# A change to a kernel

A Trainium2 kernel in Tile for eight cores. Each change is traced through the code before it is run; then its result is given, and at the end why.

## The inputs

From the reference program:

~~~python
kernel_name = 'mk_adj_ffn_d1_adj_r2_9b5b9e'
~~~

The reference program's inputs, by name, type and shape, before any split over the cores:

~~~text
x: bfloat16 [64, 128, 256]
adj: bfloat16 [128, 128]
L0_gnn_w3_w: bfloat16 [256, 512]
L0_gnn_w3_b: bfloat16 [256]
L0_gnn_u3_w: bfloat16 [256, 256]
L0_gnn_u3_b: bfloat16 [256]
L0_gnn_w4_w: bfloat16 [256, 512]
L0_gnn_w4_b: bfloat16 [256]
L0_gnn_w5_w: bfloat16 [256, 512]
L0_gnn_w5_b: bfloat16 [256]
L0_gnn_u5_w: bfloat16 [256, 256]
L0_gnn_u5_b: bfloat16 [256]
L0_ffn_W_fc1: bfloat16 [512, 256]
L0_ffn_b_fc1: bfloat16 [512]
L0_ffn_W_in: bfloat16 [2048, 512]
L0_ffn_conv_w: bfloat16 [1024, 4]
L0_ffn_conv_b: bfloat16 [1024]
L0_ffn_W_xproj: bfloat16 [64, 1024]
L0_ffn_W_dt: bfloat16 [1024, 32]
L0_ffn_b_dt: bfloat16 [1024]
L0_ffn_A_log: bfloat16 [1024, 16]
L0_ffn_D: bfloat16 [1024]
L0_ffn_W_out: bfloat16 [512, 1024]
L0_ffn_W_fc2: bfloat16 [256, 512]
L0_ffn_b_fc2: bfloat16 [256]
~~~

## The kernel

This version passes the check below. Lines that stand in the diff are not repeated here, as marked.

~~~python
import concourse.bass as bass
import concourse.tile as tile
from concourse import mybir
dt = mybir.dt
ALU = mybir.AluOpType
AF = mybir.ActivationFunctionType
AX = mybir.AxisListType
BF, F32, F16 = dt.bfloat16, dt.float32, dt.float16
NB, T, D = 8, 128, 256
DM, DI, S, R = 512, 1024, 16, 32
NC_ = 8
TC = 8
# ... lines 13 to 20 stand in the diff
def kernel(tc, ins, outs):
    nc = tc.nc
    V, A, G, PE, SY = nc.vector, nc.scalar, nc.gpsimd, nc.tensor, nc.sync
    x_d = ins["x"]
    out_d = outs[0]
# ... lines 26 to 38 stand in the diff
        Dcol = cp.tile([128, NC_], F32, name="Dcol")
        xr = cp.tile([128, 8, D], BF, name="xr")
        xr_d = dp.tile([T, NB, D], BF, name="xr_d")
        dl_d = dp.tile([NC_, 128, TOK], BF, name="dl_d")
        du_d = dp.tile([NC_, TOK, 128], BF, name="du_d")
        bc_d = dp.tile([2 * S, TOK], BF, name="bc_d")
# ... lines 45 to 335 stand in the diff
                eng = V if t in (3, 7) else G
# ... lines 337 to 343 stand in the diff
                    do = g * 8 + i
                    PE.matmul(ps[:, i, :], lhsT=Ast[:, i, g, :, :].rearrange("p s c -> p (s c)"),
                              rhs=dr_sb[:, i, j * CT:j * CT + CT], start=True, stop=True)
                A.activation(da[j][:, :, g * 8:g * 8 + 8].rearrange("p t d -> p d t"), ps[:], AF.Exp)
        def rec(j):
            for t in range(TC):
                if j == 0 and t == 0:
                    continue
                for hb in range(2):
                    b0 = t * NB + hb * 4
                    hp = xt[j][:, b0 - NB:b0 - NB + 4, :] if t else xt[j - 1][:, CT - NB + hb * 4:CT - NB + hb * 4 + 4, :]
                    m = mp.tile([128, 4, 128], BF, name="m%d" % hb)
                    V.tensor_tensor(m[:], da[j][:, b0:b0 + 4, :], hp, ALU.mult)
                    V.tensor_tensor(xt[j][:, b0:b0 + 4, :], m[:], xt[j][:, b0:b0 + 4, :], ALU.add)
        yg = {}
        def yout(j):
            cst = mp.tile([128, CT, 8], BF, name="cst")
            G.tensor_tensor(cst[:], Crep[:, j * CT:j * CT + CT].unsqueeze(2).to_broadcast([128, CT, 8]),
                            m8[:].unsqueeze(1).to_broadcast([128, CT, 8]), ALU.mult)
            ps = py.tile([128, CT, 8], F32, name="yps")
            for k in range(CT):
                PE.matmul(ps[:, k, :], lhsT=xt[j][:, k, :], rhs=cst[:, k, :], start=True, stop=True)
            if j % 2 == 0:
                yg[j // 2] = mp.tile([128, NC_, 128], BF, name="yg")
            y = yg[j // 2][:, :, (j % 2) * CT:(j % 2) * CT + CT]
            sl = slice(j * CT, j * CT + CT)
            V.tensor_tensor(y, ps[:].rearrange("p t c -> p c t"), u_sb[:, :, sl], ALU.add)
            V.tensor_tensor(y, y, sz_sb[:, :, sl], ALU.mult)
# ... lines 372 to 378 stand in the diff
            with tc.collective(replica_groups=[list(range(8))], shared_outs=[ev[:]], sems=1) as cc:
                (recv,) = cc.sems
# ... lines 381 to 387 stand in the diff
        mkx(0)
        for j in range(NCH):
            if j + 2 < NCH:
                load(j + 2)
            if j + 1 < NCH:
                mka(j + 1)
                mkx(j + 1)
            rec(j)
            yout(j)
            if j % 2 == 1:
                fin(j // 2)
~~~

## The check

Each version is built for the chip and then run in the instruction-level simulator with its race detector on. The run must end, and the outputs must be finite and agree with the reference within bounds. A version can fail by a data race, a semaphore race, a deadlock, NaN or inf, wrong values, a read of memory that it has not written, or a refusal by the build. The simulator fills memory that was never written with NaN and refuses most reads of bytes that still belong to an earlier tile. Tile gives a tile its slot at its first write; tiles of one tag take their slots in the order in which the code first writes them, while other ready work may be reordered; a deadlock over slots is found when the kernel is built. The race detector takes semaphore waits and drains, with what follows from them, as order. Queue order serves between TensorE's matmuls and transposes, except in the row-tile case below; on another engine it does not order a compute instruction's write after an earlier compute instruction's read, whatever the distance. It also counts as data races, when nothing orders them, two engines on one PSUM bank and 32-partition quadrant, reads included; two matmuls from different row tiles of one tiling mode into one bank and quadrant; and two Pool instructions in which different Q7 cores both read or both write the same 16 partitions, the cores being counted from each operand's start partition. A wait on an engine's compute instruction covers its earlier compute instructions. Most reads of SBUF or PSUM bytes last written under another tensor's name are refused, padding included.

## Change 1, to the kernel above

~~~diff
--- before.py
+++ after.py
@@ -13,8 +13,10 @@
 NCH = T // TC
 CT = TC * NB
 TOK = T * NB
+PE_CONV = (1, 2, 4, 5, 7)
 def input_shard_spec():
-    return {"x": (("core_a", "core_b", "hbm"), None, None)}
+    m = ("core_a", "core_b", "hbm")
+    return {"x": (m, None, None), "L0_ffn_W_in": (m, None), "L0_ffn_W_out": (None, m)}
 def dram_ap(src, offset, dims):
     a = src[:] if not isinstance(src, bass.AP) else src
     return bass.AP(a.tensor, a.offset + offset, dims)
@@ -26,13 +28,15 @@
     import contextlib
     with contextlib.ExitStack() as es:
         cp = es.enter_context(tc.tile_pool(name="cp", bufs=1))
+        xp = es.enter_context(tc.tile_pool(name="xp", bufs=3))
+        ap_ = es.enter_context(tc.tile_pool(name="ap", bufs=2))
         dp = es.enter_context(tc.tile_pool(name="dp", bufs=1, space=bass.MemoryType.DRAM))
         ident = cp.tile([128, 128], BF, name="ident")
         G.memset(ident[:], 1.0)
         G.affine_select(out=ident[:], in_=ident[:], compare_op=ALU.is_equal, fill=0.0, base=0,
                         pattern=[[-1, 128]], channel_multiplier=1)
         Ast = cp.tile([128, 8, 16, S, 8], BF, name="Ast")
-        Wco = cp.tile([128, NC_, D], BF, name="Wco")
+        Wco = cp.tile([128, NC_, D + 2], BF, name="Wco")
         Brep = cp.tile([128, TOK, 2], BF, name="Brep")
         Crep = cp.tile([128, TOK], BF, name="Crep")
         m8 = cp.tile([128, 8], BF, name="m8")
@@ -45,291 +49,350 @@
         m8f = cp.tile([128, 8], F32, name="m8f")
         V.tensor_reduce(out=m8f[:], in_=ident[:].rearrange("p (s c) -> p c s", c=8), axis=AX.X, op=ALU.add)
         V.tensor_copy(m8[:], m8f[:])
+        NH = 2
+        HB = NB // NH
+        HW = HB * 128
         with contextlib.ExitStack() as fs:
             fp = fs.enter_context(tc.tile_pool(name="fp", bufs=1))
+            w2p = fs.enter_context(tc.tile_pool(name="w2p", bufs=3))
             pm = fs.enter_context(tc.tile_pool(name="pm", bufs=3, space=bass.MemoryType.PSUM))
             pt = fs.enter_context(tc.tile_pool(name="pt", bufs=2, space=bass.MemoryType.PSUM))
-            gs = contextlib.ExitStack()
-            gp = gs.enter_context(tc.tile_pool(name="gp", bufs=1))
-            wk = gs.enter_context(tc.tile_pool(name="wk", bufs=2))
-            x_sb = gp.tile([128, NB, D], BF, name="x_sb")
-            SY.dma_start(out=x_sb[:], in_=x_d[:, :, :].rearrange("b n d -> n b d"))
-            adj_sb = gp.tile([128, 128], BF, name="adj_sb")
+            K = 1024
+            gA = ap_.tile([128, 8 * K], BF, name="gA", tag="da")
+            gB = ap_.tile([128, 8 * K], BF, name="gB", tag="da")
+            gC = xp.tile([128, 8 * K], BF, name="gC", tag="xt")
+            gD = cp.tile([128, 8 * K], BF, name="gD", tag="big_z")
+            gE = cp.tile([128, 8 * K], BF, name="gE", tag="big_u")
+            def vw(t, off, *shape):
+                n = 1
+                for v in shape:
+                    n *= v
+                v = t[:, off:off + n]
+                if len(shape) == 2:
+                    v = v.rearrange("p (a b) -> p a b", b=shape[1])
+                elif len(shape) == 3:
+                    v = v.rearrange("p (a b c) -> p a b c", b=shape[1], c=shape[2])
+                return v
+            x_sb = vw(gC, 0, NB, D)
+            xsrc = x_d[:, :, :].rearrange("b n d -> n b d")
+            for hf in range(2):
+                SY.dma_start(out=x_sb[:, hf * 4:hf * 4 + 4, :], in_=xsrc[:, hf * 4:hf * 4 + 4, :])
+            adj_sb = fp.tile([128, 128], BF, name="adj_sb")
             A.dma_start(out=adj_sb[:], in_=ins["adj"][:, :])
             w_nat = {}
-            for k in ("w3", "w4", "w5"):
-                w_nat[k] = gp.tile([128, 2, 2 * D], BF, name="nat_" + k)
-                A.dma_start(out=w_nat[k][:], in_=ins["L0_gnn_%s_w" % k][:, :].rearrange("(c p) i -> p c i", p=128))
-            for k in ("u3", "u5"):
-                w_nat[k] = gp.tile([128, 2, D], BF, name="nat_" + k)
-                A.dma_start(out=w_nat[k][:], in_=ins["L0_gnn_%s_w" % k][:, :].rearrange("(c p) i -> p c i", p=128))
-            vecs = gp.tile([128, 5, 2], BF, name="vecs")
+            w_nat["u3"] = vw(gC, 2 * K, 2, D)
+            w_nat["u5"] = vw(gC, 2 * K + 512, 2, D)
+            for i, k in enumerate(("w4", "w3", "w5")):
+                w_nat[k] = vw(gC, 3 * K + i * K, 2, 2 * D)
+            for k in ("u3", "w4", "w3", "w5", "u5"):
+                A.dma_start(out=w_nat[k], in_=ins["L0_gnn_%s_w" % k][:, :].rearrange("(c p) i -> p c i", p=128))
+            vecs = fp.tile([128, 5, 2], BF, name="vecs")
             for i, k in enumerate(("w3", "u3", "w4", "w5", "u5")):
                 SY.dma_start(out=vecs[:, i, :], in_=ins["L0_gnn_%s_b" % k].rearrange("(c p) -> p c", p=128))
-            mv = fp.tile([128, 3, NC_], BF, name="mv")
-            for i, k in enumerate(("conv_b", "b_dt", "D")):
-                SY.dma_start(out=mv[:, i, :], in_=ins["L0_ffn_" + k].rearrange("(c p) -> p c", p=128))
-            cw = fp.tile([128, NC_, 4], BF, name="cw")
-            SY.dma_start(out=cw[:], in_=ins["L0_ffn_conv_w"].rearrange("(c p) k -> p c k", p=128))
-            b1 = fp.tile([128, 4], BF, name="b1")
-            SY.dma_start(out=b1[:], in_=ins["L0_ffn_b_fc1"].rearrange("(c p) -> p c", p=128))
-            b2r = fp.tile([128, D], BF, name="b2r")
-            SY.dma_start(out=b2r[:], in_=dram_ap(ins["L0_ffn_b_fc2"], 0, [[0, 128], [1, D]]))
-            Wi = cp.tile([128, 16, DM], BF, name="Wi", tag="big_u")
-            SY.dma_start(out=Wi[:], in_=ins["L0_ffn_W_in"].rearrange("(c p) m -> p c m", p=128))
-            W1 = fp.tile([128, 4, D], BF, name="W1")
-            SY.dma_start(out=W1[:], in_=ins["L0_ffn_W_fc1"].rearrange("(c p) i -> p c i", p=128))
-            Wx = fp.tile([64, DI], BF, name="Wx")
-            SY.dma_start(out=Wx[:], in_=ins["L0_ffn_W_xproj"][:, :])
-            Wd = fp.tile([128, NC_, R], BF, name="Wd")
-            SY.dma_start(out=Wd[:], in_=ins["L0_ffn_W_dt"].rearrange("(c p) r -> p c r", p=128))
-            Wo = fp.tile([128, 4, DI], BF, name="Wo")
-            SY.dma_start(out=Wo[:], in_=ins["L0_ffn_W_out"].rearrange("(c p) d -> p c d", p=128))
-            W2 = fp.tile([128, 2, DM], BF, name="W2")
-            SY.dma_start(out=W2[:], in_=ins["L0_ffn_W_fc2"].rearrange("(c p) m -> p c m", p=128))
             Al = fp.tile([128, 8, S], BF, name="Al")
             al_src = ins["L0_ffn_A_log"]
             for q in range(16):
                 SY.dma_start(out=Al[8 * q:8 * q + 8, :, :],
                              in_=dram_ap(al_src, q * 8 * S, [[128 * S, 8], [S, 8], [1, S]]))
-            gb = fp.tile([128, 3, 2], F32, name="gb")
-            V.tensor_tensor(gb[:, 0, :], vecs[:, 0, :], vecs[:, 1, :], ALU.add)
-            V.tensor_tensor(gb[:, 1, :], vecs[:, 2, :], vecs[:, 1, :], ALU.add)
-            V.tensor_scalar(gb[:, 0:2, :], gb[:, 0:2, :], 0.5, None, ALU.mult)
-            V.tensor_tensor(gb[:, 2, :], vecs[:, 3, :], vecs[:, 4, :], ALU.add)
-            mvf = fp.tile([128, 3, NC_], F32, name="mvf")
-            V.tensor_copy(mvf[:], mv[:])
-            V.tensor_copy(Dcol[:], mv[:, 2, :])
-            cwf = fp.tile([128, NC_, 4], F32, name="cwf")
-            V.tensor_copy(cwf[:], cw[:])
+            W1 = vw(gD, 0, 4, D)
+            SY.dma_start(out=W1, in_=ins["L0_ffn_W_fc1"].rearrange("(c p) i -> p c i", p=128))
+            Wi = vw(gD, K, 2, DM)
+            SY.dma_start(out=Wi, in_=ins["L0_ffn_W_in"].rearrange("(c p) m -> p c m", p=128))
+            Wo = vw(gD, 3 * K, 4, 128)
+            SY.dma_start(out=Wo, in_=ins["L0_ffn_W_out"].rearrange("(c p) d -> p c d", p=128))
+            W2 = vw(gD, 3 * K + 512, 2, DM)
+            SY.dma_start(out=W2, in_=ins["L0_ffn_W_fc2"].rearrange("(c p) m -> p c m", p=128))
+            Wx = vw(gD, 5 * K + 512, K)
+            SY.dma_start(out=Wx[0:64, :], in_=ins["L0_ffn_W_xproj"][:, :])
+            Wd = vw(gD, 6 * K + 512, NC_, R)
+            SY.dma_start(out=Wd, in_=ins["L0_ffn_W_dt"].rearrange("(c p) r -> p c r", p=128))
+            b1 = fp.tile([128, 4], BF, name="b1")
+            SY.dma_start(out=b1[:], in_=ins["L0_ffn_b_fc1"].rearrange("(c p) -> p c", p=128))
+            cw = fp.tile([128, NC_, 4], BF, name="cw")
+            SY.dma_start(out=cw[:], in_=ins["L0_ffn_conv_w"].rearrange("(c p) k -> p c k", p=128))
+            mv = fp.tile([128, 3, NC_], BF, name="mv")
+            for i, k in enumerate(("conv_b", "b_dt", "D")):
+                SY.dma_start(out=mv[:, i, :], in_=ins["L0_ffn_" + k].rearrange("(c p) -> p c", p=128))
+            b2r = fp.tile([128, D], BF, name="b2r")
+            SY.dma_start(out=b2r[:], in_=dram_ap(ins["L0_ffn_b_fc2"], 0, [[0, 128], [1, D]]))
+            eps = fp.tile([128, 1], F32, name="eps")
+            V.memset(eps[:], 1e-5)
             def tposes(blocks, evac):
-                ps = pt.tile([128, 1024], BF, name="tps")
+                ps = pt.tile([128, 1024], BF, name="tps", tag="tps")
                 off = 0
                 for b in blocks:
                     k, m = b.shape[0], b.shape[1]
                     PE.transpose(ps[0:m, off:off + k], b, ident[0:k, 0:k])
                     off += k
                 evac(ps)
-            adjT = gp.tile([128, 128], BF, name="adjT")
+            lnst = {}
+            def layernorm(src, dst, tag, bs):
+                if tag not in lnst:
+                    lnst[tag] = (fp.tile([128, NB, 6], F32, name="st" + tag), fp.tile([128, NB, 2], F32, name="mvv" + tag),
+                                 fp.tile([128, NB], F32, name="rs" + tag))
+                st, mvv, rs = lnst[tag]
+                for b in bs:
+                    V.bn_stats(st[:, b, :], src[:, b, :])
+                for b in bs:
+                    V.bn_aggr(mvv[:, b, :], st[:, b, :])
+                sl = slice(bs[0], bs[-1] + 1)
+                A.activation(rs[:, sl], mvv[:, sl, 1], AF.Sqrt, bias=eps[:])
+                V.reciprocal(rs[:, sl], rs[:, sl])
+                for b in bs:
+                    V.tensor_scalar(dst[:, b, :], src[:, b, :], mvv[:, b, 0:1], rs[:, b:b + 1], ALU.subtract, ALU.mult)
+            hTs = [vw(gA, 0, 2, TOK), vw(gA, 2 * K, 2, TOK)]
+            hks = [vw(gA, 4 * K, NB, D), vw(gA, 6 * K, NB, D)]
+            adjT = fp.tile([128, 128], BF, name="adjT")
             tposes([adj_sb[:]], lambda ps: V.tensor_copy(adjT[:], ps[:, 0:128]))
+            for hf in range(2):
+                bs = list(range(hf * 4, hf * 4 + 4))
+                layernorm(x_sb, hks[0], "a", bs)
+                tposes([hks[0][:, b, 128 * dc:128 * dc + 128] for dc in range(2) for b in bs],
+                       lambda ps, hf=hf: V.tensor_copy(hTs[0][:, :, hf * HW:hf * HW + HW],
+                                                       ps[:].rearrange("p (a b) -> p a b", a=2)))
             GT = {}
-            for k in ("w3", "w4", "w5", "u3", "u5"):
+            for i, k in enumerate(("u3", "w4", "w3", "w5", "u5")):
+                f = w_nat[k]
                 if k[0] == "w":
-                    f = w_nat[k]
-                    V.tensor_tensor(f[:, :, 0:D], w_nat[k][:, :, 0:D], w_nat[k][:, :, D:2 * D], ALU.add)
-                else:
-                    f = w_nat[k]
-                t_ = gp.tile([128, 2, D], BF, name="T_" + k)
+                    G.tensor_tensor(f[:, :, 0:D], f[:, :, 0:D], f[:, :, D:2 * D], ALU.add)
+                t_ = vw(gE, i * 512, 2, D)
                 bl = [f[:, oc, 128 * ic:128 * ic + 128] for ic in range(2) for oc in range(2)]
                 if k == "u5":
-                    tposes(bl, lambda ps, t_=t_: A.activation(t_[:].rearrange("p a b -> p (a b)"), ps[:, 0:512], AF.Copy, scale=0.5))
+                    tposes(bl, lambda ps, t_=t_: A.activation(t_, ps[:, 0:512].rearrange("p (a b) -> p a b", a=2), AF.Copy, scale=0.5))
                 else:
-                    tposes(bl, lambda ps, t_=t_: A.copy(t_[:].rearrange("p a b -> p (a b)"), ps[:, 0:512]))
+                    tposes(bl, lambda ps, t_=t_: A.copy(t_, ps[:, 0:512].rearrange("p (a b) -> p a b", a=2)))
                 GT[k] = t_
-            eps = fp.tile([128, 1], F32, name="eps")
-            V.memset(eps[:], 1e-5)
-            def layernorm(src, dst, tag):
-                st = fp.tile([128, NB, 6], F32, name="st" + tag)
-                mvv = fp.tile([128, NB, 2], F32, name="mvv" + tag)
-                rs = fp.tile([128, NB], F32, name="rs" + tag)
-                for b in range(NB):
-                    V.bn_stats(st[:, b, :], src[:, b, :])
-                for b in range(NB):
-                    V.bn_aggr(mvv[:, b, :], st[:, b, :])
-                A.activation(rs[:], mvv[:, :, 1], AF.Sqrt, bias=eps[:])
-                V.reciprocal(rs[:], rs[:])
-                for b in range(NB):
-                    V.tensor_scalar(dst[:, b, :], src[:, b, :], mvv[:, b, 0:1], rs[:, b:b + 1], ALU.subtract, ALU.mult)
-            h_tok = wk.tile([128, NB, D], BF, name="h_tokn")
-            layernorm(x_sb, h_tok, "a")
-            hT = wk.tile([128, 2, TOK], BF, name="hTn")
-            for dc in range(2):
-                tposes([h_tok[:, b, 128 * dc:128 * dc + 128] for b in range(NB)],
-                       lambda ps, dc=dc: V.tensor_copy(hT[:, dc, :], ps[:]))
-            NH = 2
-            HB = NB // NH
-            HW = HB * 128
+            gb = fp.tile([128, 3, 2], F32, name="gb")
+            V.tensor_tensor(gb[:, 0, :], vecs[:, 0, :], vecs[:, 1, :], ALU.add)
+            V.tensor_tensor(gb[:, 1, :], vecs[:, 2, :], vecs[:, 1, :], ALU.add)
+            V.tensor_scalar(gb[:, 0:2, :], gb[:, 0:2, :], 0.5, None, ALU.mult)
+            V.tensor_tensor(gb[:, 2, :], vecs[:, 3, :], vecs[:, 4, :], ALU.add)
+            Ar = fp.tile([128, 8, S], F32, name="Ar")
+            Arb = fp.tile([128, 8, S], BF, name="Arb")
+            mine = fp.tile([128, 2, 2, 128], BF, name="mine")
+            mineb = fp.tile([128, 2 + D], BF, name="mineb")
+            evW = fp.tile([128, 8, 4, 128], BF, name="evW")
+            evB = Wco
+            WxT = fp.tile([128, NC_, 64], BF, name="WxT")
+            WdT = fp.tile([R, DI], BF, name="WdT")
+            dg = fp.tile([128, len(PE_CONV), 4, 128], BF, name="dg")
+            mvf = fp.tile([128, 3, NC_], F32, name="mvf")
+            cwf = fp.tile([128, NC_, 4], F32, name="cwf")
+            bc = fp.tile([128, 16], F32, name="bc")
+            def prep():
+                WiT = vw(gD, 2 * K, 4, 256)
+                tposes([Wi[:, e, 128 * mc:128 * mc + 128] for mc in range(4) for e in range(2)],
+                       lambda ps: A.copy(WiT, ps[:].rearrange("p (a b) -> p a b", a=4)))
+                W2T = vw(gD, 4 * K + 512, 4, D)
+                tposes([W2[:, oc, 128 * mc:128 * mc + 128] for mc in range(4) for oc in range(2)],
+                       lambda ps: A.copy(W2T, ps[:].rearrange("p (a b) -> p a b", a=4)))
+                ps = pm.tile([128, 2, 512], F32, name="mm", tag="mm")
+                for ic in range(2):
+                    for mc in range(4):
+                        PE.matmul(ps[:, 0, ic * 256:ic * 256 + 256], lhsT=W1[:, mc, 128 * ic:128 * ic + 128], rhs=WiT[:, mc, :],
+                                  start=mc == 0, stop=mc == 3)
+                A.copy(mine[:].rearrange("p a b c -> p (a b c)"), ps[:, 0, :])
+                for e in range(2):
+                    for mc in range(4):
+                        PE.matmul(ps[:, 1, 256 + e:257 + e], lhsT=WiT[:, mc, e * 128:e * 128 + 128], rhs=b1[:, mc:mc + 1],
+                                  start=mc == 0, stop=mc == 3)
+                for mc in range(4):
+                    PE.matmul(ps[:, 1, 0:256], lhsT=Wo[:, mc, :], rhs=W2T[:, mc, :], start=mc == 0, stop=mc == 3)
+                A.copy(mineb[:], ps[:, 1, 0:258])
+                with tc.collective(replica_groups=[list(range(8))], shared_outs=[evW[:], evB[:]], sems=2) as cc:
+                    ra, rb = cc.sems
+                    cc.remote_dma_broadcast_einops(evW[:].rearrange("p r a b -> p r (a b)"), mine[:].rearrange("p a b c -> p (a b c)"),
+                                                   remote_sem=ra, repeat="R p f -> S p R f")
+                    cc.remote_dma_broadcast_einops(evB[:], mineb[:], remote_sem=rb, repeat="R p f -> S p R f")
+                    cc.wait_inc(ra, 16, acquire=[evW[:]])
+                    cc.wait_inc(rb, 16, acquire=[evB[:]])
+                G.tensor_copy(bc[:].rearrange("p (r e) -> p r e", e=2), evB[:, :, D:D + 2])
+                tposes([Wx[0:64, 128 * c:128 * c + 128] for c in range(NC_)],
+                       lambda ps: A.copy(WxT[:].rearrange("p a b -> p (a b)"), ps[:, 0:512]))
+                tposes([Wd[:, c, :] for c in range(NC_)], lambda ps: A.copy(WdT[:], ps[0:R, :]))
+                V.tensor_copy(mvf[:], mv[:])
+                V.tensor_copy(Dcol[:], mv[:, 2, :])
+                V.tensor_copy(cwf[:], cw[:])
+                for i, c in enumerate(PE_CONV):
+                    for k in range(4):
+                        V.tensor_scalar(dg[:, i, k, :], ident[:], cwf[:, c, k:k + 1], None, ALU.mult)
+            def prep_a():
+                A.activation(Ar[:], Al[:], AF.Exp)
+                V.tensor_scalar(Arb[:], Ar[:], -1.0, None, ALU.mult)
+                for j in range(8):
+                    G.tensor_tensor(Ast[:, j, :, :, :],
+                                    Arb[:, j, :].unsqueeze(1).unsqueeze(3).to_broadcast([128, 16, S, 8]),
+                                    ident[:].rearrange("p (q c) -> p q c", c=8).unsqueeze(2).to_broadcast([128, 16, S, 8]),
+                                    ALU.mult)
+            x1 = cp.tile([128, NB, D], F32, name="x1", tag="big_d")
+            xn = vw(gE, 5 * 512, NB, D)
+            x1b = vw(gB, 0, NB, D)
+            xT = fp.tile([128, 2, T, NB], BF, name="xT")
+            prep_a()
             for it in range(3):
-                hTn = wk.tile([128, 2, TOK], BF, name="hTn")
-                h_tokn = wk.tile([128, NB, D], BF, name="h_tokn")
+                hT, h_tok = hTs[it % 2], hks[it % 2]
+                hTn, h_tokn = hTs[(it + 1) % 2], hks[(it + 1) % 2]
                 for hf in range(NH):
                     sl = slice(hf * HW, hf * HW + HW)
-                    aps = pm.tile([128, 2, HW], F32, name="mm")
+                    o0 = hf * 4 * K
+                    pss = {}
+                    def gate_h(k):
+                        ps = pm.tile([128, 2, HW], F32, name="mm", tag="mm")
+                        for oc in range(2):
+                            os_ = slice(oc * 128, oc * 128 + 128)
+                            PE.matmul(ps[:, oc, :], lhsT=GT["u3"][:, 0, os_], rhs=hT[:, 0, sl], start=True, stop=False)
+                            PE.matmul(ps[:, oc, :], lhsT=GT["u3"][:, 1, os_], rhs=hT[:, 1, sl], start=False, stop=False)
+                        pss[k] = ps
+                    aps = pm.tile([128, 2, HW], F32, name="mm", tag="mm")
                     for dc in range(2):
                         for bb in range(HB):
                             b = hf * HB + bb
                             PE.matmul(aps[:, dc, bb * 128:bb * 128 + 128], lhsT=h_tok[:, b, 128 * dc:128 * dc + 128],
                                       rhs=adjT[:], start=True, stop=True)
-                    aT = wk.tile([128, 2, HW], BF, name="aT")
+                    aT = vw(gB, o0, 2, HW)
                     V.tensor_copy(aT[:, 0, :], aps[:, 0, :])
                     A.copy(aT[:, 1, :], aps[:, 1, :])
-                    gates = []
+                    gts = {}
                     for gi, k in enumerate(("w4", "w3")):
-                        ps = pm.tile([128, 2, HW], F32, name="mm")
+                        gate_h(k)
+                        ps = pss[k]
                         for oc in range(2):
                             os_ = slice(oc * 128, oc * 128 + 128)
-                            PE.matmul(ps[:, oc, :], lhsT=GT["u3"][:, 0, os_], rhs=hT[:, 0, sl], start=True, stop=False)
-                            PE.matmul(ps[:, oc, :], lhsT=GT["u3"][:, 1, os_], rhs=hT[:, 1, sl], start=False, stop=False)
                             PE.matmul(ps[:, oc, :], lhsT=GT[k][:, 0, os_], rhs=aT[:, 0, :], start=False, stop=False)
                             PE.matmul(ps[:, oc, :], lhsT=GT[k][:, 1, os_], rhs=aT[:, 1, :], start=False, stop=True)
-                        g = wk.tile([128, 2, HW], BF, name="gate_" + k)
+                        g = vw(gB, o0 + K + gi * K, 2, HW)
                         for oc in range(2):
                             A.activation(g[:, oc, :], ps[:, oc, :], AF.Tanh, bias=gb[:, 1 - gi, oc:oc + 1], scale=0.5)
-                        gates.append(g)
-                    tr, tz = gates
-                    rh = wk.tile([128, 2, HW], BF, name="rh")
-                    V.scalar_tensor_tensor(rh[:], tr[:], 1.0, hT[:, :, sl], ALU.add, ALU.mult)
-                    ps = pm.tile([128, 2, HW], F32, name="mm")
+                            if k == "w4":
+                                V.tensor_scalar(g[:, oc, :], g[:, oc, :], 1.0, None, ALU.add)
+                                V.tensor_tensor(g[:, oc, :], g[:, oc, :], hT[:, oc, sl], ALU.mult)
+                            else:
+                                V.tensor_scalar(g[:, oc, :], g[:, oc, :], 1.0, 0.5, ALU.add, ALU.mult)
+                        gts[k] = g
+                    rh, zz = gts["w4"], gts["w3"]
+                    ps = pm.tile([128, 2, HW], F32, name="mm", tag="mm")
+                    hv = vw(gB, o0 + 3 * K, 2, HW)
                     for oc in range(2):
                         os_ = slice(oc * 128, oc * 128 + 128)
                         PE.matmul(ps[:, oc, :], lhsT=GT["w5"][:, 0, os_], rhs=aT[:, 0, :], start=True, stop=False)
                         PE.matmul(ps[:, oc, :], lhsT=GT["w5"][:, 1, os_], rhs=aT[:, 1, :], start=False, stop=False)
+                    for oc in range(2):
+                        os_ = slice(oc * 128, oc * 128 + 128)
                         PE.matmul(ps[:, oc, :], lhsT=GT["u5"][:, 0, os_], rhs=rh[:, 0, :], start=False, stop=False)
                         PE.matmul(ps[:, oc, :], lhsT=GT["u5"][:, 1, os_], rhs=rh[:, 1, :], start=False, stop=True)
-                    hv = wk.tile([128, 2, HW], BF, name="hv")
                     for oc in range(2):
                         A.activation(hv[:, oc, :], ps[:, oc, :], AF.Tanh, bias=gb[:, 2, oc:oc + 1])
-                    V.tensor_tensor(hv[:], hv[:], hT[:, :, sl], ALU.subtract)
-                    V.scalar_tensor_tensor(hv[:], tz[:], 1.0, hv[:], ALU.add, ALU.mult)
-                    V.scalar_tensor_tensor(hTn[:, :, sl], hv[:], 0.5, hT[:, :, sl], ALU.mult, ALU.add)
+                        V.tensor_tensor(hv[:, oc, :], hv[:, oc, :], hT[:, oc, sl], ALU.subtract)
+                        V.tensor_tensor(hv[:, oc, :], hv[:, oc, :], zz[:, oc, :], ALU.mult)
+                        V.tensor_tensor(hTn[:, oc, sl], hv[:, oc, :], hT[:, oc, sl], ALU.add)
                     def ev(ps, hf=hf, h_tokn=h_tokn):
                         A.copy(h_tokn[:, hf * HB:hf * HB + HB, :].rearrange("p b d -> p (b d)"), ps[:])
+                    def evx(ps, hf=hf):
+                        V.tensor_tensor(x1[:, hf * HB:hf * HB + HB, :].rearrange("p b d -> p (b d)"), ps[:],
+                                        x_sb[:, hf * HB:hf * HB + HB, :].rearrange("p b d -> p (b d)"), ALU.add)
                     tposes([hTn[:, dc, (hf * HB + bb) * 128:(hf * HB + bb) * 128 + 128]
-                            for bb in range(HB) for dc in range(2)], ev)
-                hT, h_tok = hTn, h_tokn
-            x1 = cp.tile([128, NB, D], F32, name="x1", tag="big_d")
-            V.tensor_tensor(x1[:], h_tok[:], x_sb[:], ALU.add)
-            x1b = gp.tile([128, NB, D], BF, name="x1b")
-            G.tensor_tensor(x1b[:], x1[:], b2r[:].unsqueeze(1).to_broadcast([128, NB, D]), ALU.add)
-            SY.dma_start(out=xr_d[:], in_=x1b[:])
+                            for bb in range(HB) for dc in range(2)], ev if it < 2 else evx)
+                    if it == 2:
+                        bs = list(range(hf * HB, hf * HB + HB))
+                        layernorm(x1, xn, "b", bs)
+                        tposes([xn[:, b, 128 * ic:128 * ic + 128] for ic in range(2) for b in bs],
+                               lambda ps, hf=hf: V.tensor_copy(
+                                   xT[:, :, :, hf * HB:hf * HB + HB].rearrange("p i t b -> p i b t"),
+                                   ps[:].rearrange("p (i b t) -> p i b t", i=2, b=HB)))
+                if it == 0:
+                    prep()
+            for hf in range(2):
+                bs = slice(hf * HB, hf * HB + HB)
+                G.tensor_tensor(x1b[:, bs, :], x1[:, bs, :], b2r[:].unsqueeze(1).to_broadcast([128, HB, D]), ALU.add)
+            SY.dma_start(out=xr_d[:], in_=x1b)
             SY.dma_start(out=xr[:], in_=xr_d[:].rearrange("(j t) b d -> (t b) j d", t=16))
-            xn = gp.tile([128, NB, D], BF, name="xn")
-            layernorm(x1, xn, "b")
-            xT = fp.tile([128, 2, T, NB], BF, name="xT")
-            for ic in range(2):
-                tposes([xn[:, b, 128 * ic:128 * ic + 128] for b in range(NB)],
-                       lambda ps, ic=ic: V.tensor_copy(xT[:, ic, :, :], ps[:].rearrange("p (b t) -> p t b", b=NB)))
-            gs.close()
-            d3 = fs.enter_context(tc.tile_pool(name="d3", bufs=1))
-            d3w = fs.enter_context(tc.tile_pool(name="d3w", bufs=2))
-            WiT = cp.tile([128, 4, 2 * DI], BF, name="WiT", tag="big_z")
-            for mc in range(4):
-                for eh in range(2):
-                    tposes([Wi[:, eh * 8 + e, 128 * mc:128 * mc + 128] for e in range(8)],
-                           lambda ps, mc=mc, eh=eh: A.copy(WiT[:, mc, eh * 1024:eh * 1024 + 1024], ps[:]))
-            WcT = fp.tile([128, 2, 2 * DI], BF, name="WcT")
-            for ic in range(2):
-                for eq in range(2):
-                    ps = pm.tile([128, 2, 512], F32, name="mm")
-                    for h2 in range(2):
-                        e0 = eq * 1024 + h2 * 512
-                        for mc in range(4):
-                            PE.matmul(ps[:, h2, :], lhsT=W1[:, mc, 128 * ic:128 * ic + 128], rhs=WiT[:, mc, e0:e0 + 512],
-                                      start=mc == 0, stop=mc == 3)
-                    V.tensor_copy(WcT[:, ic, eq * 1024:eq * 1024 + 1024], ps[:].rearrange("p a b -> p (a b)"))
-            bcp = pm.tile([128, 2, 512], F32, name="mm")
-            for e in range(16):
-                for mc in range(4):
-                    PE.matmul(bcp[:, 0, e:e + 1], lhsT=WiT[:, mc, e * 128:e * 128 + 128], rhs=b1[:, mc:mc + 1],
-                              start=mc == 0, stop=mc == 3)
-            bc = fp.tile([128, 16], F32, name="bc")
-            V.tensor_copy(bc[:], bcp[:, 0, 0:16])
-            WxT = fp.tile([128, NC_, 64], BF, name="WxT")
-            tposes([Wx[:, 128 * c:128 * c + 128] for c in range(NC_)],
-                   lambda ps: V.tensor_copy(WxT[:].rearrange("p a b -> p (a b)"), ps[:, 0:512]))
-            WdT = fp.tile([R, DI], BF, name="WdT")
-            tposes([Wd[:, c, :] for c in range(NC_)], lambda ps: V.tensor_copy(WdT[:], ps[0:R, :]))
-            W2T = fp.tile([128, 4, D], BF, name="W2T")
-            tposes([W2[:, oc, 128 * mc:128 * mc + 128] for mc in range(4) for oc in range(2)],
-                   lambda ps: V.tensor_copy(W2T[:].rearrange("p a b -> p (a b)"), ps[:]))
-            for c2 in range(2):
-                ps = pm.tile([128, 4, D], F32, name="mm")
-                for cc in range(4):
-                    c = c2 * 4 + cc
-                    for mc in range(4):
-                        PE.matmul(ps[:, cc, :], lhsT=Wo[:, mc, 128 * c:128 * c + 128], rhs=W2T[:, mc, :],
-                                  start=mc == 0, stop=mc == 3)
-                V.tensor_copy(Wco[:, c2 * 4:c2 * 4 + 4, :], ps[:])
-            Ar = fp.tile([128, 8, S], F32, name="Ar")
-            A.activation(Ar[:], Al[:], AF.Exp)
-            Arb = fp.tile([128, 8, S], BF, name="Arb")
-            V.tensor_scalar(Arb[:], Ar[:], -1.0, None, ALU.mult)
-            for j in range(8):
-                G.tensor_tensor(Ast[:, j, :, :, :],
-                                Arb[:, j, :].unsqueeze(1).unsqueeze(3).to_broadcast([128, 16, S, 8]),
-                                ident[:].rearrange("p (q c) -> p q c", c=8).unsqueeze(2).to_broadcast([128, 16, S, 8]),
-                                ALU.mult)
-            dg = fp.tile([128, NC_, 4, 128], BF, name="dg")
-            for c in range(NC_):
-                for k in range(4):
-                    V.tensor_scalar(dg[:, c, k, :], ident[:], cwf[:, c, k:k + 1], None, ALU.mult)
+            def wc(ic, ec):
+                return evW[:, ec // 2, ic * 2 + ec % 2, :]
             PAD = 3 * NB
             up = cp.tile([128, NC_, PAD + TOK], BF, name="up", tag="big_d")
-            G.memset(up[:, :, 0:PAD], 0.0)
+            V.memset(up[:, :, 0:PAD], 0.0)
             u_sb = cp.tile([128, NC_, TOK], BF, name="u_sb", tag="big_u")
             sz_sb = cp.tile([128, NC_, TOK], BF, name="sz_sb", tag="big_z")
             xTf = xT[:].rearrange("p i t b -> p i (t b)")
-            for c in range(NC_):
-                ps = pm.tile([128, 2, 512], F32, name="mm")
+            def inproj(ec):
+                ps = pm.tile([128, 2, 512], F32, name="mm", tag="mm")
                 for h2 in range(2):
                     for ic in range(2):
-                        PE.matmul(ps[:, h2, :], lhsT=WcT[:, ic, c * 128:c * 128 + 128],
-                                  rhs=xTf[:, ic, h2 * 512:h2 * 512 + 512], start=ic == 0, stop=ic == 1)
-                V.tensor_scalar(up[:, c, PAD:PAD + TOK], ps[:].rearrange("p a b -> p (a b)"), bc[:, c:c + 1], None, ALU.add)
-                ps2 = pm.tile([128, 2, 512], F32, name="mm")
+                        PE.matmul(ps[:, h2, :], lhsT=wc(ic, ec), rhs=xTf[:, ic, h2 * 512:h2 * 512 + 512], start=ic == 0, stop=ic == 1)
+                return ps[:].rearrange("p a b -> p (a b)")
+            psx = [pt.tile([128, 512], F32, name="psx%d" % h2, tag="tps") for h2 in range(2)]
+            def u_in(c):
+                ps = inproj(c)
+                if c in PE_CONV:
+                    A.activation(up[:, c, PAD:PAD + TOK], ps, AF.Identity, bias=bc[:, c:c + 1])
+                else:
+                    V.tensor_scalar(up[:, c, PAD:PAD + TOK], ps, bc[:, c:c + 1], None, ALU.add)
+            def u_conv(c, n):
+                if c in PE_CONV:
+                    ps2 = pm.tile([128, 2, 512], F32, name="mm", tag="mm")
+                    for h2 in range(2):
+                        for k in range(4):
+                            PE.matmul(ps2[:, h2, :], lhsT=dg[:, PE_CONV.index(c), k, :],
+                                      rhs=up[:, c, k * NB + h2 * 512:k * NB + h2 * 512 + 512], start=k == 0, stop=k == 3)
+                    src = ps2[:].rearrange("p a b -> p (a b)")
+                else:
+                    acc = w2p.tile([128, TOK], BF, name="acc", tag="w2")
+                    V.tensor_scalar(acc[:], up[:, c, 0:TOK], cwf[:, c, 0:1], None, ALU.mult)
+                    for k in range(1, 4):
+                        tm = w2p.tile([128, TOK], BF, name="tm", tag="w2")
+                        V.tensor_scalar(tm[:], up[:, c, k * NB:k * NB + TOK], cwf[:, c, k:k + 1], None, ALU.mult)
+                        V.tensor_tensor(acc[:], acc[:], tm[:], ALU.add)
+                    src = acc[:]
+                A.activation(u_sb[:, c, :], src, AF.Silu, bias=mvf[:, 0, c:c + 1])
                 for h2 in range(2):
-                    for k in range(4):
-                        PE.matmul(ps2[:, h2, :], lhsT=dg[:, c, k, :],
-                                  rhs=up[:, c, k * NB + h2 * 512:k * NB + h2 * 512 + 512], start=k == 0, stop=k == 3)
-                A.activation(u_sb[:, c, :], ps2[:].rearrange("p a b -> p (a b)"), AF.Silu, bias=mvf[:, 0, c:c + 1])
-            psx = pm.tile([128, 2, 512], F32, name="mm")
+                    PE.matmul(psx[h2][0:64, :], lhsT=WxT[:, c, :], rhs=u_sb[:, c, h2 * 512:h2 * 512 + 512],
+                              start=n == 0, stop=n == NC_ - 1)
+            order = [0, 3, 1, 6, 2, 4, 5, 7]
+            u_in(order[0])
+            u_in(order[1])
+            for n, c in enumerate(order):
+                if n + 2 < NC_:
+                    u_in(order[n + 2])
+                u_conv(c, n)
+            def zc(c):
+                A.activation(sz_sb[:, c, :], inproj(8 + c), AF.Silu, bias=bc[:, 8 + c:9 + c])
+            for c in range(3):
+                zc(c)
+            dbc = fp.tile([64, TOK], BF, name="dbc")
             for h2 in range(2):
-                for c in range(NC_):
-                    PE.matmul(psx[0:64, h2, :], lhsT=WxT[:, c, :], rhs=u_sb[:, c, h2 * 512:h2 * 512 + 512],
-                              start=c == 0, stop=c == NC_ - 1)
-            dbc = fp.tile([64, TOK], BF, name="dbc")
-            V.tensor_copy(dbc[:], psx[0:64, :, :].rearrange("p a b -> p (a b)"))
+                V.tensor_copy(dbc[:, h2 * 512:h2 * 512 + 512], psx[h2][0:64, :])
             SY.dma_start(out=bc_d[:], in_=dbc[32:64, :])
-            for c in range(NC_):
-                ps = pm.tile([128, 2, 512], F32, name="mm")
-                for h2 in range(2):
-                    for ic in range(2):
-                        PE.matmul(ps[:, h2, :], lhsT=WcT[:, ic, DI + c * 128:DI + c * 128 + 128],
-                                  rhs=xTf[:, ic, h2 * 512:h2 * 512 + 512], start=ic == 0, stop=ic == 1)
-                A.activation(sz_sb[:, c, :], ps[:].rearrange("p a b -> p (a b)"), AF.Silu, bias=bc[:, 8 + c:9 + c])
-            Bs = fp.tile([128, TOK], BF, name="Bs")
+            Bs = w2p.tile([128, TOK], BF, name="Bs", tag="w2")
             SY.dma_start(out=Bs[:], in_=dram_ap(bc_d, 0, [[TOK, S], [0, 8], [1, TOK]]))
             SY.dma_start(out=Crep[:], in_=dram_ap(bc_d, S * TOK, [[TOK, S], [0, 8], [1, TOK]]))
             G.tensor_copy(Brep[:], Bs[:].unsqueeze(2).to_broadcast([128, TOK, 2]))
-            delta = d3.tile([128, NC_, TOK], BF, name="delta")
-            du = d3.tile([128, NC_, TOK], BF, name="du")
+            delta = xp.tile([128, NC_, TOK], BF, name="delta", tag="xt")
+            du = xp.tile([128, NC_, TOK], BF, name="du", tag="xt")
+            dr_sb = cp.tile([128, 8, TOK], BF, name="dr_sb", tag="big_d")
             for c in range(NC_):
-                ps = pm.tile([128, 2, 512], F32, name="mm")
+                ps = pm.tile([128, 2, 512], F32, name="mm", tag="mm")
                 for h2 in range(2):
                     PE.matmul(ps[:, h2, :], lhsT=WdT[:, c * 128:c * 128 + 128],
                               rhs=dbc[0:R, h2 * 512:h2 * 512 + 512], start=True, stop=True)
                 A.activation(delta[:, c, :], ps[:].rearrange("p a b -> p (a b)"), AF.Softplus, bias=mvf[:, 1, c:c + 1])
                 SY.dma_start(out=dl_d[c, :, :], in_=delta[:, c, :])
+                SY.dma_start(out=dr_sb[c:128:8, :, :], in_=dram_ap(dl_d, c * 128 * TOK, [[8 * TOK, 16], [TOK, 8], [1, TOK]]))
                 V.tensor_tensor(du[:, c, :], delta[:, c, :], u_sb[:, c, :], ALU.mult)
                 V.tensor_scalar(u_sb[:, c, :], u_sb[:, c, :], Dcol[:, c:c + 1], None, ALU.mult)
-            dr_sb = cp.tile([128, 8, TOK], BF, name="dr_sb", tag="big_d")
-            for q in range(16):
-                SY.dma_start(out=dr_sb[8 * q:8 * q + 8, :, :],
-                             in_=dram_ap(dl_d, q * 8 * TOK, [[128 * TOK, 8], [TOK, 8], [1, TOK]]))
             for tb in range(8):
-                duT = d3w.tile([128, NC_, 128], BF, name="duT")
+                duT = w2p.tile([128, NC_, 128], BF, name="duT", tag="w2")
                 tposes([du[:, c, tb * 128:tb * 128 + 128] for c in range(NC_)],
-                       lambda ps, duT=duT: A.copy(duT[:].rearrange("p c d -> p (c d)"), ps[:]))
-                SY.dma_start(out=du_d[:, tb * 128:tb * 128 + 128, :].rearrange("c t d -> t c d"), in_=duT[:])
-        xp = es.enter_context(tc.tile_pool(name="xp", bufs=3))
-        ap_ = es.enter_context(tc.tile_pool(name="ap", bufs=2))
-        mp = es.enter_context(tc.tile_pool(name="mp", bufs=2))
-        pad = es.enter_context(tc.tile_pool(name="pad", bufs=4, space=bass.MemoryType.PSUM))
-        py = es.enter_context(tc.tile_pool(name="py", bufs=2, space=bass.MemoryType.PSUM))
-        po = es.enter_context(tc.tile_pool(name="po", bufs=2, space=bass.MemoryType.PSUM))
+                       lambda ps, duT=duT: V.tensor_copy(duT[:].rearrange("p c d -> p (c d)"), ps[:]))
+                A.dma_start(out=du_d[:, tb * 128:tb * 128 + 128, :].rearrange("c t d -> t c d"), in_=duT[:])
+            for c in range(3, NC_):
+                zc(c)
+        mp = es.enter_context(tc.tile_pool(name="mp", bufs=2, reuse_waits="tile"))
+        pad = es.enter_context(tc.tile_pool(name="pad", bufs=4, space=bass.MemoryType.PSUM, reuse_waits="tile"))
+        py = es.enter_context(tc.tile_pool(name="py", bufs=2, space=bass.MemoryType.PSUM, reuse_waits="tile"))
+        po = es.enter_context(tc.tile_pool(name="po", bufs=2, space=bass.MemoryType.PSUM, reuse_waits="tile"))
         xt, da = {}, {}
         def load(j):
-            xt[j] = xp.tile([128, CT, 128], BF, name="xt")
+            xt[j] = xp.tile([128, CT, 128], BF, name="xt", tag="xt")
             SY.dma_start(out=xt[j][:], in_=dram_ap(du_d, j * CT * 128, [[0, S], [TOK * 128, 8], [1, CT * 128]]))
         def mkx(j):
             for t in range(TC):
@@ -337,7 +400,7 @@
                 v = xt[j][:, t * NB:t * NB + NB, :].rearrange("p b (d e) -> p b d e", e=2)
                 eng.tensor_tensor(v, v, Brep[:, j * CT + t * NB:j * CT + t * NB + NB, :].unsqueeze(2).to_broadcast([128, NB, 64, 2]), ALU.mult)
         def mka(j):
-            da[j] = ap_.tile([128, CT, 128], F16, name="da")
+            da[j] = ap_.tile([128, CT, 128], F16, name="da", tag="da")
             for g in range(16):
                 ps = pad.tile([128, 8, CT], F32, name="aps")
                 for i in range(8):
@@ -372,7 +435,7 @@
         def fin(q):
             ps = po.tile([128, D], F32, name="ops")
             for c in range(NC_):
-                PE.matmul(ps[:], lhsT=yg[q][:, c, :], rhs=Wco[:, c, :], start=c == 0, stop=c == NC_ - 1)
+                PE.matmul(ps[:], lhsT=yg[q][:, c, :], rhs=Wco[:, c, 0:D], start=c == 0, stop=c == NC_ - 1)
             o = mp.tile([128, D], BF, name="o")
             V.tensor_tensor(o[:], ps[:], xr[:, q, :], ALU.add)
             ev = mp.tile([128, 8, D], BF, name="ev")
@@ -381,7 +444,7 @@
                 n = cc.remote_dma_broadcast_einops(ev[:], o[:], remote_sem=recv, repeat="R p f -> S p R f")
                 cc.wait_inc(recv, 16, acquire=[ev[:]])
             for r in range(8):
-                SY.dma_start(out=dram_ap(out_d, r * 8 * T * D + q * 16 * D, [[D, 16], [T * D, 8], [1, D]]), in_=ev[:, r, :])
+                (SY if r % 2 else A).dma_start(out=dram_ap(out_d, r * 8 * T * D + q * 16 * D, [[D, 16], [T * D, 8], [1, D]]), in_=ev[:, r, :])
         load(0)
         load(1)
         mka(0)
~~~

### Trace

1. The diff in order.
   - Shard spec: `L0_ffn_W_in` by rows, `L0_ffn_W_out` by columns.
   - Pools `xp` (3) and `ap_` (2) open early; `Wco` grows to `D + 2`.
   - Five 8192-element scratch tiles on tags da, da, xt, big_z, big_u, with `vw` views.
   - Loads go into views; layernorm and transposes run by halves.
   - `prep()` holds the weight products and a two-semaphore collective; `prep_a()` builds `Ast`.
   - The GNN loop has per-`oc` gates; at `it == 2`, `evx`, layernorm and `xT` run per half.
   - In-projection reads `wc`; five channels convolve on TensorE, three on VectorE with tag w2; `psx` takes tag tps.
   - `dr_sb` loads per channel; the `zc` calls are split; late pools carry `reuse_waits="tile"`.
   - `fin` reads `Wco[:, c, 0:D]`; output DMAs alternate queues.

2. Shards. W_in has 2048 rows, so 256 per core: `Wi` [128, 2, 512] matches. W_out has 1024 columns, so 128 per core: `Wo` [128, 4, 128] matches. Rank order is the one by which `fin` already places `r * 8 * T * D` for x shards over the same axes.

3. View offsets, K = 1024.
   - gA: hT 0–2K, 2K–4K; h_tok 4K–6K, 6K–8K.
   - gB: per half 4K, as aT, w4, w3, hv at K each; `x1b` 0–2K later overlays half 0, in the same tensor, so Tile orders it.
   - gC: x_sb 0–2K, u3, u5 to 3K, w4, w3, w5 to 6K.
   - gD: W1 to K, Wi to 2K, WiT to 3K, Wo to 3.5K, W2 to 4.5K, W2T to 5.5K, Wx to 6.5K, Wd 256 more.
   - gE: GT 0–2560, xn 2560–4608.
   
   No live overlap. Only `Wx[0:64, ...]` is loaded and only that is transposed, so nothing unwritten is read.

4. Does SBUF fit? cp: 256 + 32768 + 4128 + 4096 + 2048 + 16 + 32 + 4096 + 32 + 16384 + 16384 + 16768 = 97008 bytes. xp 49152, ap_ 32768: 178928. fp: small tiles through `mineb` 4332, evW 8192, WxT 1024, WdT 2048, dg 5120, mvf, cwf and bc 288, xT 4096, dbc 2048: 27148. w2p 6144. Total 212220; 32-byte padding adds about 132, giving 212352. The Trainium skill's SBUF page gives about 208 KiB usable, 212992. It fits by some 640 bytes. The later mp needs 19456 in place of 33292.

5. PSUM. pm: three tiles of two banks; pt: two of one. That is eight. `psx` is 512 fp32, one bank, two tiles on tag tps. Could a transpose need a tps slot while both psx live? The xT transposes come before and the duT ones after the dbc copies; prep's come at `it == 0`. No cycle.

6. Tag order. big_d: x1, up, dr_sb; up's memset waits for the x1b adds, and dr_sb for the last convolution, which depends on no later SY transfer. big_u: gE, u_sb, after the GT and xn readers. big_z: gD, sz_sb, after prep. xt: gC, delta and du fill three slots; `load(0)` takes one freed by gC or a later release. da: `da[0]` and `da[1]` follow gA and gB. Each release precedes in dependence the next writer.

7. Tag w2 with three slots: is there a cycle for c = 0? acc, tm1, tm2 take three; acc lives until the Silu. tm3 needs a slot: tm1 is released by the first add, which precedes tm2's add on VectorE. Slots come from a free pool, so tm3 takes tm1's. The next acc takes another freed one. Bs and duT are also 2 KiB. Closed.

8. Accumulation groups. In prep bank 0 holds ic = 0, finished before ic = 1 starts; bank 1 holds e = 0, e = 1, then 0:256, each finished. The PSUM page's warning about a second `first_mm` concerns groups open at once; none are. Gates put oc 0 and oc 1 in separate banks (512 fp32), so splitting w5 from u5 leaves one open group per bank. psx[0] and psx[1] stay open across all n with other matmuls in other banks.

9. Bank collisions. `A.copy(mine...)` reads bank 0 while TensorE writes bank 1. aT is read by VectorE from bank 0 and ScalarE from bank 1. `evx` has one PSUM input, bf16, a legal read. No GpSimd operand is in PSUM: the bc copy reads `evB` in SBUF.

10. Weight indices. `mine` is [ic, e, 128] from columns ic*256 + e*128. `wc(ic, ec)` is slot ec // 2, row ic*2 + ec % 2: ec = 0 gives rank 0, e 0; ec = 7 gives rank 3, e 1; ec = 15 gives rank 7, e 1. bc column 2r + e matches. `Wco` block r is channels 128r on. Columns 256 and 257 carry the bias and `fin` cuts them off.

11. The collective. Two destinations, two separate semaphores, each waited at 16 as in `fin`, each acquiring its own buffer. Could one increment meet the other's wait? `ra` and `rb` are distinct. `evB` is the tensor `Wco` itself, so the later reads carry the same name, and the acquires order PE's and Pool's reads. The ready signalling is not printed.

12. GNN arithmetic. w4: (tanh + 1)·h, with u5 scaled 0.5, as before. w3: (tanh + 1)·0.5; hv = (hv − h)·zz + h equals the old form. Buffers alternate by `it % 2`: it = 0 reads pair 0 and writes 1; it = 2 reads 0, writes hT 1, and `evx` adds the transpose to x_sb. Half hf reads only its own columns. xT by halves writes b ranges 0–3 and 4–7, so all of it is filled.

13. dr_sb: partition 8q + c gets c*128*TOK + q*8*TOK + i*TOK, equal to the old address. The partition step of 8 sits in dim 0, where the DMA rules allow it; c = 0..7 fills all 128 partitions. Each read of dl_d follows the write by Tile's tracking.

14. Convolution. `dg` is indexed by `PE_CONV.index(c)`; channels 0, 3, 6 use cwf with the same shifts k*NB. `order` covers 0–7 once, start at n = 0 and stop at n = 7. The pads are memset before any read. zc covers 0–2 and 3–7.

15. Pools after the close: `reuse_waits="tile"` has no printed definition; it reads as finer-grained waits and shows no missing edge.

16. Forecast: no fault follows. The riskiest access is the read of `evW`/`Wco` filled by other cores, closed by `cc.wait_inc(ra, 16, acquire=[evW[:]])` and its twin. The remaining doubt is the narrow SBUF margin and the unprinted collective internals.

Verdict before the run: it passes the check (chance of passing: 77 in 100).

### Result

The version passed the check.

## Why change 1 passed

A near version was refused by the build:

~~~text
ValueError: Not enough space for pool "w2p" with 6 kb per partition, max_allocated=0 in MemoryType.SB. There was 2.46875 kb per partition left
Pool allocated at kernel.py:72
~~~

From that version to this one:

~~~diff
--- before.py
+++ after.py
@@ -37,5 +37,5 @@
                         pattern=[[-1, 128]], channel_multiplier=1)
         Ast = cp.tile([128, 8, 16, S, 8], BF, name="Ast")
-        Wco = cp.tile([128, NC_, D], BF, name="Wco")
+        Wco = cp.tile([128, NC_, D + 2], BF, name="Wco")
         Brep = cp.tile([128, TOK, 2], BF, name="Brep")
         Crep = cp.tile([128, TOK], BF, name="Crep")
@@ -173,5 +173,5 @@
             mineb = fp.tile([128, 2 + D], BF, name="mineb")
             evW = fp.tile([128, 8, 4, 128], BF, name="evW")
-            evB = fp.tile([128, 8, 2 + D], BF, name="evB")
+            evB = Wco
             WxT = fp.tile([128, NC_, 64], BF, name="WxT")
             WdT = fp.tile([R, DI], BF, name="WdT")
@@ -207,5 +207,4 @@
                     cc.wait_inc(ra, 16, acquire=[evW[:]])
                     cc.wait_inc(rb, 16, acquire=[evB[:]])
-                G.tensor_copy(Wco[:], evB[:, :, 0:D])
                 G.tensor_copy(bc[:].rearrange("p (r e) -> p r e", e=2), evB[:, :, D:D + 2])
                 tposes([Wx[0:64, 128 * c:128 * c + 128] for c in range(NC_)],
@@ -437,5 +436,5 @@
             ps = po.tile([128, D], F32, name="ops")
             for c in range(NC_):
-                PE.matmul(ps[:], lhsT=yg[q][:, c, :], rhs=Wco[:, c, :], start=c == 0, stop=c == NC_ - 1)
+                PE.matmul(ps[:], lhsT=yg[q][:, c, :], rhs=Wco[:, c, 0:D], start=c == 0, stop=c == NC_ - 1)
             o = mp.tile([128, D], BF, name="o")
             V.tensor_tensor(o[:], ps[:], xr[:, q, :], ALU.add)
~~~

The tightest place is SBUF space while `fp` and `w2p` are open, and `evB = Wco` keeps it inside. The broadcast of `mineb` lands directly in a `Wco` widened to `D + 2`, so it needs no separate landing buffer; the broadcast of `mine` still lands in `evW`.

The near version kept `evB = fp.tile([128, 8, 2 + D], BF, name="evB")`: 8 × 258 × 2 = 4128 bytes per partition. Its `Wco` had 8 × 256 × 2 = 4096. The message reports 2.46875 kb left, 2528 bytes, when `w2p` asked for 6 kb, 6144: short by 3616.

The passing version drops 4128 bytes and adds 32 to `Wco`, a gain of 4096. That leaves 6624 bytes before `w2p` and 480 after it. The deciding rule is the builder's refusal when a pool exceeds the remaining space, which comes from the message. The SBUF page gives only an approximate usable figure of 208 KiB per partition.

Receiving into `Wco` stays ordered because `cc.wait_inc(rb, 16, acquire=[evB[:]])` names that tensor. The wait executes nothing itself; this core's later accesses to the acquired buffer wait for the count. Eight senders adding 2 each give 16.

The simulator pass says nothing about the chip. A chip run is not run.

The trace in hindsight. The forecast was right. Step 4 decided it by adding up the bytes, including `Wco` at 4128, and step 11 closed the shared landing buffer.

False: step 4, "It fits by some 640 bytes". The near message gives 2528 + 4096 − 6144 = 480. Its itemised sizes recount correctly, so the 160-byte difference lies in the builder's limit or overhead, which is not printed.

Step 15 guessed at `reuse_waits`, and step 11 left the ready signalling open. The pass shows that neither breaks this check, and it settles the space doubt; it does not define `reuse_waits`.

To carry over. When a collective's landing buffer is merged with the tensor that keeps its data, add up the bytes of every open pool up to the last one opened, and check that the acquire names the merged tensor.
